# A change to a kernel

A Trainium2 kernel in raw Bass. Each change is traced through the code before it is run; then its result is given, and at the end why.

## The inputs

From the reference program:

~~~python
kernel_name = 'mk_sandwich_d1_jaxref_r4_ddaa05'
_drawn_inputs = setup_inputs
def setup_inputs(seed: int=0):
    np.random.seed(seed)
    _w = jnp.asarray
    def _L0_attn_setup():
        import jax, jax.numpy as jnp
        import numpy as np
        import math
        D_MODEL = 512
        N_HEADS = 16
        D_HEAD = 128
        BATCH = 2
        SEQ = 512
        key = jax.random.key(seed)
        ks = jax.random.split(key, 5)
        std = 0.02
        x = jax.random.normal(ks[0], (BATCH, SEQ, D_MODEL), dtype=jnp.float32)
        W_Q = std * jax.random.normal(ks[1], (N_HEADS, D_HEAD, D_MODEL), dtype=jnp.float32)
        W_K = std * jax.random.normal(ks[2], (N_HEADS, D_HEAD, D_MODEL), dtype=jnp.float32)
        W_V = std * jax.random.normal(ks[3], (N_HEADS, D_HEAD, D_MODEL), dtype=jnp.float32)
        W_O = std * jax.random.normal(ks[4], (N_HEADS, D_MODEL, D_HEAD), dtype=jnp.float32)
        return {'x': x, 'W_Q': W_Q, 'W_K': W_K, 'W_V': W_V, 'W_O': W_O}
    _L0_attn_in = _L0_attn_setup()
    def _L0_ffn_setup():
        import jax, jax.numpy as jnp
        import numpy as np
        D_MODEL = 512
        HIDDEN = int(2 * D_MODEL * 4 / 3)
        def ternary_quant(w):
            s = jnp.mean(jnp.abs(w))
            q = jnp.clip(jnp.round(w / s), -1.0, 1.0) * s
            return w + jax.lax.stop_gradient(q - w)
        key = jax.random.key(seed)
        k0, k1, k2, k3 = jax.random.split(key, 4)
        x = jax.random.normal(k0, (4, 1024, D_MODEL), dtype=jnp.float32)
        std_in = 1.0 / np.sqrt(D_MODEL)
        std_h = 1.0 / np.sqrt(HIDDEN)
        w1 = jax.random.uniform(k1, (HIDDEN, D_MODEL), jnp.float32, -std_in, std_in)
        w3 = jax.random.uniform(k2, (HIDDEN, D_MODEL), jnp.float32, -std_in, std_in)
        w2 = jax.random.uniform(k3, (D_MODEL, HIDDEN), jnp.float32, -std_h, std_h)
        return {'x': x, 'w1': w1, 'w3': w3, 'w2': w2}
    _L0_ffn_in = _L0_ffn_setup()
    _d = {'L0_attn_x': _L0_attn_in['x'], 'L0_attn_W_Q': _L0_attn_in['W_Q'], 'L0_attn_W_K': _L0_attn_in['W_K'], 'L0_attn_W_V': _L0_attn_in['W_V'], 'L0_attn_W_O': _L0_attn_in['W_O'], 'L0_ffn_w1': _L0_ffn_in['w1'], 'L0_ffn_w3': _L0_ffn_in['w3'], 'L0_ffn_w2': _L0_ffn_in['w2']}
    _x0 = _d['L0_attn_x']
    _d['L0_attn_x'] = jax.random.normal(jax.random.fold_in(jax.random.key(seed), 1), (2, 1024, 512), dtype=_x0.dtype)
    del _x0
    return _d
def setup_inputs(seed=0):
    import zlib
    import numpy as np
    out = dict(_drawn_inputs(seed))
    spreads = {}
    factors = {}
    for name, (base, spread) in spreads.items():
        noise = np.random.default_rng([zlib.crc32(name.encode()), seed]).standard_normal(out[name].shape)
        drawn = base * np.exp(spread * noise) if base else spread * noise
        out[name] = jnp.asarray(drawn.astype(out[name].dtype))
    for name, factor in factors.items():
        out[name] = (out[name] * factor).astype(out[name].dtype)
    return out
~~~

## The kernel

This version passes the check below. Parts that the changes do not touch are left out, as marked.

~~~python
from contextlib import ExitStack
import concourse.bass as bass
from concourse import mybir
ALU = mybir.AluOpType
ACT = mybir.ActivationFunctionType
AX = mybir.AxisListType
F32 = mybir.dt.float32
F32R = mybir.dt.float32r
BF16 = mybir.dt.bfloat16
P = 128
BATCH, SEQ, D = 2, 1024, 512
HEADS, E = 16, 128
HIDDEN = int(2 * D * 4 / 3)
C = D // P
QT = SEQ // P
TOK = BATCH * SEQ
XT = TOK // P
NH = BATCH * HEADS
BODY = 4
TURNS = (NH - BODY) // BODY
HALF = 512
MC = -(-HIDDEN // P)
G = TOK // HALF
GT = HALF // P
# ... lines 25 to 27 left out
EPS = 1e-5
WIDTH = [256, 256, 384, 512]
FILL = [0, 1, 2, 3, 4, 6, 8, 10]
FILLS = 12
# ... lines 32 to 38 stand in the diff
PROJ_HI = {"K0": 1, "K1": 2, "Q0": 3, "Q1": 4}
ACC_BANK = {"K0": 0, "O0": 1, "K1": 0, "PV1": 1, "O1": 0, "V0": 1, "O2": 0, "V1": 1, "O3": 0, "O4": 1,
            "PV0": 0, "O5": 1, "Q0": 0, "O6": 1, "Q1": 0, "O7": 1}
# ... lines 42 to 48 stand in the diff
TP_BEFORE = {("T7", 0): ("T6-", 0), ("T7", 1): ("T6-", 1), ("T0", 0): ("T7", 0), ("T1", 1): ("T7", 1),
             ("VA", 1): ("T1", 1), ("T2", 0): ("T0", 0), ("T3", 0): ("T2", 0), ("VB", 1): ("VA", 1),
             ("T4", 0): ("T3", 0), ("T4", 1): ("VB", 1), ("T5", 0): ("T4", 0), ("T5", 1): ("T4", 1),
# ... lines 52 to 61 stand in the diff
    def __init__(self, n, turn=None, steps=FULL, before=ACC_BEFORE):
        self.n, self.turn, self.steps, self.before = n, turn, steps, before
    def at(self, per_head, offset):
        fixed = per_head * self.n + offset
        return fixed if self.turn is None else self.turn * (BODY * per_head) + fixed
    def slot(self, n):
        return (self.n + n) % 2
def heads_of(eng):
    yield Head(0, steps=FIRST, before=ACC_BEFORE_FIRST)
# ... lines 71 to 76 left out
    yield Head(NH, steps=TAIL, before=ACC_BEFORE_TAIL)
def block_kernel(nc, x, wq, wk, wv, wo, w1, w3, w2, out):
    ctx = ExitStack()
    with ctx:
        def sem(name):
            return ctx.enter_context(nc.semaphore(name))
        R_COLS = 2 * C * TOK + 5 * 2 * C * E + 2 * 2 * SEQ + 2 * SEQ + 2 * 2 * SEQ + 2 * SEQ + 2 * QT * HALF
        F_COLS = 4 * 512 + 2 * SEQ + QT * D + SEQ
        with nc.sbuf_tensor("arena_late", [P, R_COLS], F32) as arena_late:
# ... lines 86 to 92 left out
        def at_column(which, first, *shape):
            n = 1
            for s in shape:
                n *= s
            assert first + n <= (F_COLS if which == "f" else R_COLS)
            a = {"r": arena_r, "late": arena_late, "f": arena_f}[which][:, first:first + n]
            names = "abcd"[:len(shape)]
            sizes = {names[i]: shape[i] for i in range(1, len(shape))}
            return a.rearrange(f"p ({' '.join(names)}) -> p {' '.join(names)}", **sizes)
# ... lines 102 to 110 left out
        w_k = take("r", "w_k", 2, C, E)
        w_v = take("r", "w_v", 2, C, E)
        w_q = take("r", "w_q", 2, C, E)
        w_o = take("r", "w_o", 2, 2, C * E)
        kt = take("r", "kt", 2, 2, SEQ)
        qt = take("r", "qt", 2, SEQ)
        v = take("r", "v", 2, 2, QT * E)
        zt = take("r", "zt", 2, SEQ)
        pt = take("r", "pt", 2, QT, HALF)
        raw_k, raw_v, raw_q, raw_o = (take("f", f"raw_{w}", D) for w in "kvqo")
# ... lines 121 to 127 stand in the diff
        w13t = at_column("r", 0, MC, 2, C, P)
        w2t = at_column("r", MC * 2 * D, MC, D)
# ... lines 130 to 137 stand in the diff
        x1nt = at_column("r", start["pt"], 2, C, HALF)
        spare = [first + k * HALF for first, last in ((start["kt"] + 2 * SEQ, start["v"]),
                                                      (start["v"] + 2 * SEQ, start["pt"]),
                                                      (start["pt"] + 2 * C * HALF, R_COLS))
                 for k in range((last - first) // HALF)]
# ... lines 143 to 151 stand in the diff
        varp = small[:, 40:42]
        rstd = small[:, 42:44]
        power = small[:, 44:45]
        totals = small[:, 48:51]
        scales = small[:, 51:54]
        above = small[:, 54:57]
        below = small[:, 57:60]
        squared = small[:, 71:72]
        abssum = small[:, 80:80 + PIECES]
        mv3 = small[:, 116:124].rearrange("p (a b) -> p a b", b=2)
        scaled3 = small[:, 124:128]
        rstd3 = small[:, 128:132]
# ... lines 164 to 169 stand in the diff
        identity_b = ctx.enter_context(nc.sbuf_tensor("identity_b", [P, P], BF16))
        mask = ctx.enter_context(nc.sbuf_tensor("mask", [P, P], BF16))
        score = [ctx.enter_context(nc.psum_tensor(f"score{i}", [P, SEQ], F32)) for i in range(2)]
        tp = [ctx.enter_context(nc.psum_tensor(f"tp{i}", [P, HALF], F32)) for i in range(2)]
        accum = [ctx.enter_context(nc.psum_tensor(f"accum{i}", [P, HALF], F32)) for i in range(2)]
# ... lines 175 to 181 stand in the diff
        s_xt, s_xhi, s_xlo = sem("s_xt"), sem("s_xhi"), sem("s_xlo")
        s_raw = {w: sem(f"s_raw_{w}") for w in "kvqo"}
        s_split_hi = {w: sem(f"s_split_hi_{w}") for w in "kvqo"}
        s_split = {w: sem(f"s_split_{w}") for w in "kvqo"}
        s_proj, s_projhi, s_projlo = sem("s_proj"), sem("s_projhi"), sem("s_projlo")
        s_vt, s_vhi, s_vlo = sem("s_vt"), sem("s_vhi"), sem("s_vlo")
        s_score, s_negmax, s_exp = sem("s_score"), sem("s_negmax"), sem("s_exp")
        s_rinv, s_norm = sem("s_rinv"), sem("s_norm")
        s_t, s_thi, s_tlo = sem("s_t"), sem("s_thi"), sem("s_tlo")
        s_pv, s_zhi, s_zlo = sem("s_pv"), sem("s_zhi"), sem("s_zlo")
        s_o = sem("s_o")
        s_sum = sem("s_sum")
        s_part = sem("s_part")
        s_accfree = sem("s_accfree")
        s_passed = [sem("s_passed_pool"), sem("s_passed_dve")]
# ... lines 197 to 203 stand in the diff
        s_stage = [sem(f"s_stage{i}") for i in range(2)]
        s_fbn, s_fvar, s_feps, s_frstd = sem("s_fbn"), sem("s_fvar"), sem("s_feps"), sem("s_frstd")
        s_y, s_x1 = sem("s_y"), sem("s_x1")
        s_x1n, s_x1t = sem("s_x1n"), sem("s_x1t")
        s_x1hi, s_x1lo = sem("s_x1hi"), sem("s_x1lo")
        s_now = sem("s_now")
        s_h, s_silu, s_gated, s_ghi, s_glo = (sem(f"s_{n}") for n in ("h", "silu", "gated", "ghi", "glo"))
        s_f = sem("s_f")
        s_obn, s_ovar, s_oeps, s_orstd = sem("s_obn"), sem("s_ovar"), sem("s_oeps"), sem("s_orstd")
        s_oscale = sem("s_oscale")
        s_oshift, s_onorm, s_fin, s_out = sem("s_oshift"), sem("s_onorm"), sem("s_fin"), sem("s_out")
# ... lines 215 to 219 left out
        def alone(eng, which):
            eng.sem_inc(s_passed[which], 1)
# ... lines 222 to 227 left out
        def pt_block(hilo, i, j0, n):
            q = slice(i % 4 * P, (i % 4 + 1) * P)
            js = list(range(j0, j0 + n))
            last = 4 * (i // 4) + 3
            runs = []
            if last in js and key_slot(i // 4, last) != last:
                js.remove(last)
                runs = [(last - j0, 1, pt[:, hilo, QT - 1:QT, q])]
# ... lines 236 to 241 stand in the diff
            return w2t[:, n - 2 * MC, :]
        def weight_of(n):
            return (n % 2, n // 2) if n < 2 * MC else (2, n - 2 * MC)
        def ternary_in_head(n, i, lag):
# ... lines 246 to 253 stand in the diff
            return (tp + accum)[j][:, :]
        @block.sync
        def _(sp):
            def load(w, src, head):
                dst = {"k": raw_k, "v": raw_v, "q": raw_q, "o": raw_o}[w]
# ... lines 259 to 270 stand in the diff
                b, half = (g + 1) // 2, (g + 1) % 2
                sp.dma_start(stage[j % 2][:, 0:1, :], running[bass.ds(b, 1), :, bass.ds(half * 4 + j, 1), :]
                             .rearrange("q p a d -> p q (a d)")).then_inc(s_stage[j % 2], 16)
# ... lines 274 to 282 stand in the diff
            load("v", wv, 0)
            load("q", wq, 0)
            load("o", wo, 0)
            for n in range(4, 12):
                load_x(n)
            sp.wait_ge(s_split["k"], 1)
            load("k", wk, 1)
            sp.wait_ge(s_split["v"], 1)
# ... lines 291 to 302 left out
            for h in heads_of(sp):
                last = h.turn is None
                if not (last and h.n + 2 > NH - 1):
                    sp.wait_ge(s_split["q"], h.at(1, 2))
                    load("q", wq, h.at(1, 2) % HEADS)
                if not (last and h.n + 3 > NH - 1):
                    sp.wait_ge(s_split["k"], h.at(1, 3))
                    load("k", wk, h.at(1, 3) % HEADS)
                    sp.wait_ge(s_split["v"], h.at(1, 3))
                    load("v", wv, h.at(1, 3) % HEADS)
                if h.n % BODY == 0 and not (last and h.n == 0):
                    quad = h.turn if h.turn is not None else QUADS - 1
                    b = bass.ds(h.turn // (HEADS // BODY), 1) if h.turn is not None else bass.ds(BATCH - 1, 1)
# ... lines 316 to 322 stand in the diff
                        if h.n == NH - 3 and i == 0:
                            load_tile(-1, 0)
                        if h.n == NH - 2 and i == 3:
                            sp.wait_ge(s_proj, 6 * (NH - 1) + PROJ["V1"])
# ... lines 327 to 332 stand in the diff
                if h.n % BODY == 0 and not (last and h.n == 0):
                    sp.wait_ge(s_sum, h.at(QT, 8))
                    sp.dma_start(running[b, :, 4:8, :].rearrange("b p i d -> p (b i) d"), acc[:, 4:8, :]
# ... lines 336 to 358 stand in the diff
            nc.gpsimd.memset(identity[:, :], 0.0).then_inc(s_mask, 1)
            nc.gpsimd.memset(mask[:, :], 0.0).then_inc(s_mask, 1)
            nc.gpsimd.memset(identity_b[:, :], 0.0).then_inc(s_mask, 1)
            nc.gpsimd.memset(power, -0.5).then_inc(s_mask, 1)
            for turn in range(TURNS):
                nc.gpsimd.memset(keep[:, turn:turn + 1], 0.0 if turn * BODY % HEADS == 0 else 1.0).then_inc(s_mask, 1)
            nc.gpsimd.memset(ones[:, :], 1.0).then_inc(s_const, 1)
            pool.wait_ge(s_mask, 4 + TURNS)
            for m in (identity, identity_b):
                nc.gpsimd.affine_select(out=m[:, :], in_=m[:, :], compare_op=ALU.not_equal, fill=1.0, base=0,
                                        pattern=[[-1, P]], channel_multiplier=1).then_inc(s_const, 1)
            nc.gpsimd.affine_select(out=mask[:, :], in_=mask[:, :], compare_op=ALU.is_ge, fill=MASKED, base=0,
# ... lines 371 to 413 stand in the diff
                alone(pool, 0)
                nc.gpsimd.tensor_scalar(varp[:, k:k + 1], mv[:, k, 1:2], EPS, None, ALU.add).then_inc(s_feps, 1)
                pool.wait_ge(s_feps, count)
                nc.gpsimd.tensor_tensor(rstd[:, k:k + 1], varp[:, k:k + 1], power, ALU.pow).then_inc(s_frstd, 1)
                pool.wait_ge(s_frstd, count)
                alone(pool, 0)
# ... lines 420 to 429 left out
            def second_step(g, j):
# ... lines 431 to 436 left out
                nc.gpsimd.tensor_scalar(x1n[:, j, :], x1_next[:, j, :], mv[:, 1, 0:1], rstd[:, 1:2],
                                        ALU.subtract, ALU.mult).then_inc(s_x1n, 1)
            for h in heads_of(pool):
# ... lines 440 to 443 left out
                    break
                fixed = h.turn is None
                for i in range(QT):
                    pool.wait_ge(s_rinv, h.at(QT, i + 1))
# ... lines 448 to 464 stand in the diff
                    if fixed and h.n == NH - 1:
                        if i in POOL_SECOND:
                            second_step(-1, POOL_SECOND[i])
                        if i in POOL_FIRST:
                            first_step(-1, POOL_FIRST[i])
                if fixed and h.n == 0:
                    pool.wait_ge(s_abs, PIECES)
# ... lines 472 to 512 left out
        def _(act):
            def x_hi(n):
                act.wait_ge(s_xt, n + 1)
                nc.scalar.activation(xnt_by_chunk[:, n // QT, 0, :, n % QT * P:(n % QT + 1) * P], tp[n % 2][:, :].rearrange("p (c q) -> p c q", c=C),
                                     ACT.Copy).then_inc(s_xhi, 1)
            def proj_hi(op, slot, count, hi_count, bank):
                half = slice(int(op[1]) * HALF, (int(op[1]) + 1) * HALF)
                act.wait_ge(s_proj, count)
                dst = kt[:, slot, 0, half] if op[0] == "K" else qt[:, 0, half]
                nc.scalar.activation(dst, accum[bank][:, :], ACT.Copy, scale=1.0 if op[0] == "K" else SCALE
                                     ).then_inc(s_projhi, 1)
            def v_hi(op, slot, count, bank):
# ... lines 525 to 530 stand in the diff
                if n >= WEIGH:
                    act.wait_ge(s_abs, n - WEIGH + 1)
                act.dma_start(weigh[:, n % WEIGH, :], (w1, w3, w2)[which][:, m, :]).then_inc(s_weigh[n % WEIGH], 16)
            def weigh_next(count):
                for _, n in zip(range(count), pieces):
# ... lines 536 to 538 left out
                    if WEIGH <= n + WEIGH - 1 < PIECES and n:
                        load_to_weigh(n + WEIGH - 1)
            for n in range(8):
                x_hi(n)
# ... lines 543 to 548 stand in the diff
            for n in range(8, 12):
                x_hi(n)
# ... lines 551 to 556 stand in the diff
                weigh_next(1)
            for n in range(12, XT):
                x_hi(n)
                weigh_next(1)
            def x1_hi(j, bank, count):
                act.wait_ge(s_x1t, count)
                nc.scalar.activation(x1nt[:, 0, :, j * P:(j + 1) * P], bank.rearrange("p (c q) -> p c q", c=C), ACT.Copy
                                     ).then_inc(s_x1hi, 1)
            for h in heads_of(act):
                for i, step in enumerate(h.steps):
                    if "S" in step:
                        act.wait_ge(s_negmax, h.at(QT, i + 1))
                        if i >= 2 or h.n > 0:
                            before = fill(h, i - 2, i - 2 >= 4) if i >= 2 else h.at(FILLS, (-2, 0)[i])
# ... lines 571 to 574 left out
                    for op in step:
# ... lines 576 to 583 left out
                        elif op[0] == "T":
# ... lines 585 to 589 left out
                            for f, (bank, j0, n) in enumerate(fills_of(op)):
                                act.wait_ge(s_t, h.at(FILLS, FILL[q] + 1 + f - (FILLS if q == 7 else 0)))
                                src = tp[bank][:, 0:n * P].rearrange("p (j q) -> p j q", q=P)
                                for k, (at, m, dst) in enumerate(pt_block(0, q, j0, n)):
                                    ins = nc.scalar.activation(dst, src[:, at:at + m, :], ACT.Copy)
# ... lines 595 to 600 stand in the diff
                at = lambda per, off: g * per + off
                for m in range(MC):
                    act.wait_ge(s_h, at(MC, m + 1))
# ... lines 604 to 609 stand in the diff
                            act.wait_ge(s_fin, at(GT, 0))
                        nc.scalar.activation(x1_now, x1_next, ACT.Copy).then_inc(s_now, 1)
                def normalise(j):
                    act.wait_ge(s_oshift, at(GT, j + 1))
                    if first:
                        act.wait_ge(s_part, 32 * QUADS)
                    else:
                        act.wait_ge(s_out, at(GT * 16, 0))
# ... lines 618 to 625 left out
            with act.Fori(1, G - 1) as g:
                group(g, False, True)
            group(G - 1, False, False)
        @block.vector
        def _(dve):
# ... lines 631 to 644 stand in the diff
                nc.vector.tensor_tensor(xnt_by_chunk[:, n // QT, 1, :, cols],
                                        tp[n % 2][:, :].rearrange("p (c q) -> p c q", c=C),
                                        f32(xnt_by_chunk[:, n // QT, 0, :, cols]), ALU.subtract).then_inc(s_xlo, 1)
            def proj_lo(op, slot, count, hi_count, bank):
                half = slice(int(op[1]) * HALF, (int(op[1]) + 1) * HALF)
                if op[0] == "V":
                    dve.wait_ge(s_proj, count)
                    nc.vector.tensor_copy(vt[:, half], accum[bank][:, :]).then_inc(s_projlo, 1)
                    return
                dve.wait_ge(s_projhi, hi_count)
                if op[0] == "K":
                    nc.vector.tensor_tensor(kt[:, slot, 1, half], accum[bank][:, :], f32(kt[:, slot, 0, half]),
                                            ALU.subtract).then_inc(s_projlo, 1)
                else:
                    nc.vector.scalar_tensor_tensor(qt[:, 1, half], accum[bank][:, :], SCALE, f32(qt[:, 0, half]),
                                                   ALU.mult, ALU.subtract).then_inc(s_projlo, 1)
            def v_lo(op, slot, count, bank):
                half = slice(HALF * (op == "VB"), HALF * (op == "VB") + HALF)
# ... lines 663 to 682 stand in the diff
            v_lo("VA", 0, 1, 0)
# ... lines 684 to 693 stand in the diff
                dve.wait_ge(s_o, h.at(QT, i + 1 - QT))
                if (h.n - 1) % BODY == 0 and i == 0:
                    dve.wait_ge(s_accfree, h.turn + 1 if h.turn is not None else QUADS)
                if h.turn is not None and h.n == 1:
                    nc.vector.scalar_tensor_tensor(acc[:, i, :], acc[:, i, :], keep[:, bass.ds(h.turn, 1)],
                                                   accum[ACC_BANK[f"O{i}"]][:, :], ALU.mult, ALU.add).then_inc(s_sum, 1)
                else:
                    nc.vector.tensor_tensor(acc[:, i, :], accum[ACC_BANK[f"O{i}"]][:, :], acc[:, i, :], ALU.add
                                            ).then_inc(s_sum, 1)
# ... lines 703 to 709 stand in the diff
                dve.wait_ge(s_fbn, count)
                alone(dve, 1)
                nc.vector.bn_aggr(mv[:, k, :], stats[:, k, :]).then_inc(s_fvar, 1)
            def first_stats(g, j):
                dve.wait_ge(s_stage[j % 2], g * 64 + (64 + 32 + 32 * (j // 2)))
                statistics(0, stage[j % 2][:, 0, :], g * (2 * GT) + (2 * (GT + j) + 1))
            def second_stats(g, j):
                dve.wait_ge(s_x1, g * GT + (GT + j + 1))
                if j or not isinstance(g, int) or g >= 0:
                    dve.wait_ge(s_x1n, g * GT + (GT + j))
                statistics(1, x1_next[:, j, :], g * (2 * GT) + (2 * (GT + j) + 2))
# ... lines 721 to 725 left out
            for h in heads_of(dve):
                for i, step in enumerate(h.steps):
# ... lines 728 to 736 left out
                    for op in step:
# ... lines 738 to 747 left out
                        elif op[0] == "T":
                            q = tile_of(op)
                            for f, (bank, j0, n) in enumerate(fills_of(op)):
                                dve.wait_ge(s_thi, h.at(FILLS, FILL[q] + 1 + f - (FILLS if q == 7 else 0)))
                                src = tp[bank][:, 0:n * P].rearrange("p (j q) -> p j q", q=P)
                                for (at, m, hi), (_, _, lo) in zip(pt_block(0, q, j0, n), pt_block(1, q, j0, n)):
                                    ins = nc.vector.tensor_tensor(lo, src[:, at:at + m, :], f32(hi), ALU.subtract)
# ... lines 755 to 781 left out
            def group(g, first, more):
                at = lambda per, off: g * per + off
                for m in range(MC):
                    dve.wait_ge(s_silu, at(MC, m + 1))
                    if m or not first:
                        dve.wait_ge(s_glo, at(MC, m))
                    nc.vector.scalar_tensor_tensor(ghid, score[m % 2][:, HALF:2 * HALF], scales[:, 1:2], gate,
                                                   ALU.mult, ALU.mult).then_inc(s_gated, 1)
# ... lines 790 to 803 stand in the diff
                            x1_lo(k, x1_bank(k), at(GT, GT + k + 1))
                    dve.wait_ge(s_f, at(GT, j + 1))
                    nc.vector.bn_stats(stats3[:, j, :], ff_bank(j)).then_inc(s_obn, 1)
                    dve.wait_ge(s_obn, at(GT, j + 1))
                    alone(dve, 1)
                    nc.vector.bn_aggr(mv3[:, j, :], stats3[:, j, :]).then_inc(s_ovar, 1)
# ... lines 810 to 814 left out
        def _(pe):
            pe.wait_ge(s_const, 4)
            def x_transpose(n, free):
                pe.wait_ge(s_xn, n + 1)
# ... lines 819 to 825 stand in the diff
                first = int(op[1]) * HALF
                w = {"K": w_k, "V": w_v, "Q": w_q}[op[0]]
                for c in range(C):
                    for k, (a, b) in enumerate(((0, 0), (0, 1), (1, 0))):
                        ins = nc.tensor.matmul(accum[bank][:, :], w[:, a, c, :],
                                               xnt_flat[:, x_columns(batch, b, c, first, HALF)],
                                               start=(c == 0 and k == 0), stop=(c == C - 1 and k == 2))
                ins.then_inc(s_proj, 1)
            def v_transpose(op, bank):
                base = 4 * (op == "VB")
                for j in range(4):
                    ins = nc.tensor.transpose(tp[bank][:, j * P:(j + 1) * P], vt[:, (base + j) * P:(base + j + 1) * P],
# ... lines 838 to 873 left out
            def tp_free(h, op, bank):
# ... lines 875 to 877 left out
                was, _ = TP_BEFORE[op, bank]
# ... lines 879 to 886 left out
            def scores(h, i):
# ... lines 888 to 893 left out
                dst, slot = score[i % 2], h.slot(0)
# ... lines 895 to 902 left out
            def p_transpose(h, op):
                q = tile_of(op)
                pe.wait_ge(s_norm, h.at(QT, q + 1 - (QT if q == 7 else 0)))
                for bank, j0, n in fills_of(op):
                    tp_free(h, op, bank)
                    for j in range(n):
                        ins = nc.tensor.transpose(tp[bank][:, j * P:(j + 1) * P],
                                                  probs[:, q % 2, (j0 + j) * P:(j0 + j + 1) * P], identity[:, :])
                    ins.then_inc(s_t, 1)
            def values(h, op):
                group = int(op[2])
                slot = h.slot(-1 if group else 0)
# ... lines 915 to 918 left out
                dst = accum[ACC_BANK[op]]
                tiles = 4 * group + 4
                for j in range(tiles):
                    first = max(0, j - 4 * group)
                    q = slice(min(first, 2) * P, HALF)
                    for n, (a, b) in enumerate(((0, 0), (0, 1), (1, 0))):
                        ins = nc.tensor.matmul(dst[:, q], v[:, slot, a, j * P:(j + 1) * P],
# ... lines 926 to 928 left out
            def output(h, i):
                slot = h.slot(-1)
# ... lines 931 to 935 left out
                for n, (a, b) in enumerate(((0, 0), (0, 1), (1, 0))):
                    ins = nc.tensor.matmul(accum[ACC_BANK[f"O{i}"]][:, :], zt[:, a, i * P:(i + 1) * P],
                                           w_o[:, slot, b, :], start=(n == 0), stop=(n == 2))
                ins.then_inc(s_o, 1)
            def x1_transpose(j, count, bank, free):
                pe.wait_ge(s_x1n, count)
                pe.wait_ge(*free)
                for c in range(C):
                    ins = nc.tensor.transpose(bank[:, c * P:(c + 1) * P], x1n[:, j, c * P:(c + 1) * P], identity[:, :])
# ... lines 945 to 980 left out
            def group(g, first, more):
                at = lambda per, off: g * per + off
                for m in range(MC):
# ... lines 984 to 989 left out
                    for w in range(2):
                        for c in range(C):
                            for b in range(2):
                                ins = nc.tensor.matmul(score[m % 2][:, w * HALF:(w + 1) * HALF], w13t[:, m, w, c, :],
# ... lines 994 to 996 left out
                for j in range(GT):
# ... lines 998 to 1001 left out
                    for m in range(MC):
# ... lines 1003 to 1006 left out
                        for a in range(2):
                            ins = nc.tensor.matmul(ff_bank(j), gt[a][m][:, j * P:(j + 1) * P], w2t[:, m, :],
# ... lines 1009 to 1027 left out
    w2 = np.pad(a["L0_ffn_w2"].T, ((0, MC * P - HIDDEN), (0, 0))).reshape(MC, P, D)
# ... lines 1029 to 1045 left out
~~~

## The check

Each version is built for the chip and then run in the instruction-level simulator with its race detector on. The run must end, and the outputs must be finite and agree with the reference within bounds. A version can fail by a data race, a semaphore race, a deadlock, NaN or inf, wrong values, a read of memory that it has not written, or a refusal by the build. The simulator fills memory that was never written with NaN and refuses most reads of bytes that still belong to an earlier tile. The race detector takes semaphore waits and drains, with what follows from them, as order. Queue order serves between TensorE's matmuls and transposes, except in the row-tile case below; on another engine it does not order a compute instruction's write after an earlier compute instruction's read, whatever the distance. It also counts as data races, when nothing orders them, two engines on one PSUM bank and 32-partition quadrant, reads included; two matmuls from different row tiles of one tiling mode into one bank and quadrant; and two Pool instructions in which different Q7 cores both read or both write the same 16 partitions, the cores being counted from each operand's start partition. A wait on an engine's compute instruction covers its earlier compute instructions. Most reads of SBUF or PSUM bytes last written under another tensor's name are refused, padding included.

## Change 1, to the kernel above

~~~diff
--- before.py
+++ after.py
@@ -32,7 +32,7 @@
 FULL = [["S", "K0", "T7", "O"], ["S", "K1", "PV1", "T0", "O"], ["S", "T1", "V0", "O"], ["S", "T2", "V1", "VA", "O", "T3"],
         ["S", "VB", "O"], ["S", "PV0", "T4", "O"], ["S", "Q0", "T5", "O"], ["S", "Q1", "T6", "O"]]
 FIRST = [[op for op in s if op not in ("T7", "PV1", "O")] for s in FULL]
-MEANS = [["S", "M"] + FULL[0][1:]] + FULL[1:]
+MEANS = [FULL[0] + ["M"]] + FULL[1:]
 LAST = [[op for op in s if op[0] not in "KVQ"] for s in FULL]
 TAIL = [["T7", "O"], ["O"], ["PV1", "O"], ["X0", "O"], ["X1", "O"], ["X2", "O"], ["X3", "O"], ["O"]]
 PROJ = {"K0": 1, "K1": 2, "V0": 3, "V1": 4, "Q0": 5, "Q1": 6}
@@ -42,7 +42,7 @@
 ACC_BEFORE = {"K0": "Q1-", "O0": "O7-", "K1": "K0", "PV1": "O0", "O1": "K1", "V0": "PV1", "O2": "O1", "V1": "V0",
               "O3": "O2", "O4": "V1", "PV0": "O3", "O5": "O4", "Q0": "PV0", "O6": "O5", "Q1": "Q0", "O7": "O6"}
 ACC_BEFORE_FIRST = {"K0": "Q1-", "K1": "K0", "V0": "Q1-", "V1": "V0", "PV0": "K1", "Q0": "PV0", "Q1": "Q0"}
-ACC_BEFORE_MEANS = {**ACC_BEFORE, "M": "Q1-", "K0": "M"}
+ACC_BEFORE_MEANS = {**ACC_BEFORE, "M": "K0", "K1": "M"}
 ACC_BEFORE_LAST = {**ACC_BEFORE, "O1": "Q1-", "O4": "PV1"}
 ACC_BEFORE_TAIL = {"O0": "O7-", "O1": "PV0-", "PV1": "O0", "O2": "O1", "O3": "O2", "O4": "PV1", "O5": "O4",
                    "O6": "O5", "O7": "O6"}
@@ -52,10 +52,11 @@
              ("T6", 0): ("T5", 0), ("T6", 1): ("T5", 1)}
 PIECES = 3 * MC
 TERNARY = NH - 3
+LATE = 2 * QT - 1
 DVE_FIRST, POOL_FIRST = ({2 * j + k: j for j in range(GT)} for k in (0, 1))
 DVE_SECOND, POOL_SECOND = ({2 * j + k: j for j in range(GT)} for k in (2, 3))
-CHUNK_FIRST, CHUNK_SECOND = ({2 * j + k: j for j in range(GT)} for k in (2, 4))
-LATE = (NH - TERNARY) * QT - 1
+CHUNK_FIRST, CHUNK_SECOND = ({2 * j + k: j for j in range(GT)} for k in (1, 3))
+NX = 8
 WEIGH = 8
 ONE_BANK = {"T0": 0, "T1": 1, "T2": 0, "T3": 0, "VA": 1, "VB": 1}
 class Head:
@@ -121,7 +122,6 @@
         probs = take("f", "probs", 2, SEQ)
         acc = take("f", "acc", QT, D)
         vt = take("f", "vt", SEQ)
-        xin = probs.rearrange("p a (b d) -> p (a b) d", d=D)
         xnt_flat = xnt.rearrange("p a b s -> p (a b s)")
         xnt_by_chunk = xnt.rearrange("p a b (c s) -> p a b c s", c=C)
         weigh = acc
@@ -130,8 +130,9 @@
         w2t_end = MC * 3 * D
         assert w2t_end <= start["w_v"]
         extra = ctx.enter_context(nc.sbuf_tensor("extra", [P, 6 * D], F32)).rearrange("p (a b) -> p a b", b=D)
-        is_less = [extra[:, 0, :], extra[:, 1, :]]
-        wraw = [extra[:, 2, :], extra[:, 3, :]]
+        xin = [at_column("f", start["probs"] + k * D, D) for k in range(4)] + [extra[:, k, :] for k in range(4)]
+        is_less = [extra[:, 0, :], extra[:, 1, :], raw_v, raw_o]
+        wraw = [extra[:, 2, :], extra[:, 3, :], raw_k, raw_q]
         stage = [extra[:, 4:6, :], at_column("late", start["w_v"], 2, D)]
         x1_next = at_column("late", start["kt"], GT, D)
         x1n = at_column("late", start["v"], GT, D)
@@ -143,9 +144,9 @@
         gt = [[at_column("r", spare[2 * m + a], HALF) for m in range(MC)] for a in range(2)]
         x1_now = at_column("f", start["probs"], GT, D)
         fin = at_column("f", start["acc"], GT, D)
-        gate = raw_o
+        gate = at_column("f", start["vt"] + D, D)
         ghid = at_column("f", start["vt"], D)
-        small = ctx.enter_context(nc.sbuf_tensor("small", [P, 176], F32))
+        small = ctx.enter_context(nc.sbuf_tensor("small", [P, 256], F32))
         negmax, rowsum, rinv = small[:, 0:8], small[:, 8:16], small[:, 16:24]
         stats = small[:, 24:36].rearrange("p (a b) -> p a b", b=6)
         mv = small[:, 36:40].rearrange("p (a b) -> p a b", b=2)
@@ -164,6 +165,9 @@
         factor3 = small[:, 132:136]
         shift3 = small[:, 136:140]
         stats3 = small[:, 150:174].rearrange("p (a b) -> p a b", b=6)
+        stats_x = small[:, 174:174 + 6 * NX].rearrange("p (a b) -> p a b", b=6)
+        mv_x = small[:, 222:222 + 2 * NX].rearrange("p (a b) -> p a b", b=2)
+        varp_x, rstd_x = small[:, 238:238 + NX], small[:, 246:246 + NX]
         keep = small[:, 140:140 + TURNS]
         identity = ctx.enter_context(nc.sbuf_tensor("identity", [P, P], F32))
         ones = ctx.enter_context(nc.sbuf_tensor("ones", [P, P], F32))
@@ -175,7 +179,7 @@
         running = nc.dram_tensor("running", [BATCH, P, QT, D], F32, kind="Internal").ap()
         s_const = sem("s_const")
         s_mask = sem("s_mask")
-        s_xin = [sem(f"s_xin{i}") for i in range(4)]
+        s_xin = [sem(f"s_xin{i}") for i in range(NX)]
         s_bn, s_var = sem("s_bn"), sem("s_var")
         s_eps, s_rstd = sem("s_eps"), sem("s_rstd")
         s_xn = sem("s_xn")
@@ -197,7 +201,7 @@
         s_ptzero = sem("s_ptzero")
         s_weigh = [sem(f"s_weigh{i}") for i in range(WEIGH)]
         s_acczero = sem("s_acczero")
-        s_w = [sem(f"s_w{i}") for i in range(2)]
+        s_w = [sem(f"s_w{i}") for i in range(4)]
         s_abs = sem("s_abs")
         s_tot, s_mean, s_thr = sem("s_tot"), sem("s_mean"), sem("s_thr")
         s_less, s_tern = sem("s_less"), sem("s_tern")
@@ -236,6 +240,22 @@
             return [(js[0] - j0, len(js), pt[:, hilo, js[0]:js[0] + len(js), q])] + runs
         def x_columns(batch, hilo, c, first, n):
             return bass.ds(batch * (2 * C * SEQ) + ((hilo * C + c) * SEQ + first), n)
+        def splits_at(h, i):
+            left = NH - 1 - h.n if h.turn is None else NH
+            if i == 0 and left >= 1:
+                yield "q", h.at(1, 2), h.at(16, 32), h.at(6, 6)
+            if i == 2 and left >= 2:
+                yield "k", h.at(1, 3), h.at(16, 48), h.at(6, 8)
+            if i == 4 and left >= 2:
+                yield "v", h.at(1, 3), h.at(16, 48), h.at(6, 10)
+            if i == 6 and left >= 0:
+                yield ("o", h.slot(0)), h.at(1, 1), h.at(16, 16), None
+        def weight_parts(w):
+            raw = {"k": raw_k, "v": raw_v, "q": raw_q, "o": raw_o}[w[0]]
+            dst = {"k": w_k, "v": w_v, "q": w_q}.get(w[0])
+            if dst is None:
+                return raw, w_o[:, w[1], 0, :], w_o[:, w[1], 1, :]
+            return [raw] + [dst[:, p, :, :].rearrange("p c e -> p (c e)") for p in range(2)]
         def ternary_place(n):
             if n < 2 * MC:
                 return w13t[:, n // 2, n % 2, :, :].rearrange("p c h -> p (c h)")
@@ -246,8 +266,13 @@
             k = (n - TERNARY) * QT + i - 1 - lag
             return [k] if 0 <= k < LATE else []
         def ternary_in_group(m, lag):
-            k = LATE + m - lag
-            return [k] if LATE <= k < PIECES else []
+            k = LATE + 2 * (m - lag)
+            return [n for n in (k, k + 1) if LATE <= n < PIECES]
+        def piece_slot(n):
+            return n % 2 if n < LATE else (n - LATE) % 4
+        def slot_use(n):
+            uses = [k for k in range(n + 1) if piece_slot(k) == piece_slot(n)]
+            return len(uses), uses[-2] if len(uses) > 1 else None
         def x1_bank(j):
             return score[(j // 2 + 1) % 2][:, j % 2 * HALF:(j % 2 + 1) * HALF]
         def ff_bank(j):
@@ -259,12 +284,16 @@
                 sp.dma_start(dst, src[head]).then_inc(s_raw[w], 16)
             def load_weight(n):
                 which, m = weight_of(n)
-                if n >= 2:
-                    sp.wait_ge(s_tern, n - 1)
-                sp.dma_start(wraw[n % 2], (w1, w3, w2)[which][:, m, :]).then_inc(s_w[n % 2], 16)
+                slot, before = piece_slot(n), slot_use(n)[1]
+                if before is not None:
+                    sp.wait_ge(s_tern, before + 1)
+                elif slot >= 2:
+                    sp.wait_ge(s_split["k" if slot == 2 else "q"], NH)
+                sp.dma_start(wraw[slot], (w1, w3, w2)[which][:, m, :]).then_inc(s_w[slot], 16)
             def loads_at(n, i):
                 k = (n - TERNARY) * QT + i
-                return (0, 1) if k == 0 else () if k == 1 else (k - 1, k) if i == 0 else (k,)
+                at = (0, 1) if k == 0 else () if k == 1 else (k - 1, k) if i == 0 else (k,)
+                return [p for p in at if p < LATE]
             def load_tile(g, j):
                 if j >= 2:
                     sp.wait_ge(s_x1, g * GT + (GT + j - 1))
@@ -274,9 +303,9 @@
                 sp.dma_start(stage[j % 2][:, 1, :], x[bass.ds(g * HALF + (HALF + j * P), P), :]
                              ).then_inc(s_stage[j % 2], 16)
             def load_x(n):
-                if n >= 4:
-                    sp.wait_ge(s_xt, n - 3)
-                sp.dma_start(xin[:, n % 4, :], x[n * P:(n + 1) * P, :]).then_inc(s_xin[n % 4], 16)
+                if n >= NX:
+                    sp.wait_ge(s_xt, n - NX + 1)
+                sp.dma_start(xin[n % NX], x[n * P:(n + 1) * P, :]).then_inc(s_xin[n % NX], 16)
             for n in range(4):
                 load_x(n)
             load("k", wk, 0)
@@ -316,7 +345,7 @@
                     sp.wait_ge(s_sum, h.at(QT, 4))
                     sp.dma_start(running[b, :, 0:4, :].rearrange("b p i d -> p (b i) d"), acc[:, 0:4, :]
                                  ).then_inc(s_part, 16)
-                if last and h.n >= TERNARY and h.n < NH:
+                if last and TERNARY <= h.n < NH:
                     for i in range(QT if h.n == NH - 1 else QT - 1):
                         for n in loads_at(h.n, i):
                             load_weight(n)
@@ -327,6 +356,9 @@
                             load_tile(-1, 1)
                         if h.n == NH - 1 and i in (2, 4):
                             load_tile(-1, i // 2 + 1)
+                        if h.n == NH - 1 and i == QT - 1:
+                            for n in range(LATE, LATE + 4):
+                                load_weight(n)
                 if not (last and h.n + 1 > NH - 1):
                     sp.wait_ge(s_split["o"], h.at(1, 1))
                     load("o", wo, h.at(1, 1) % HEADS)
@@ -336,23 +368,19 @@
                                  ).then_inc(s_part, 16)
                     sp.wait_ge(s_part, 32 * (quad + 1) if last else h.turn * 32 + 32)
                     sp.sem_inc(s_accfree, 1)
-            def store(g):
-                for j in range(GT):
-                    sp.wait_ge(s_fin, g * GT + (j + 1))
-                    sp.dma_start(out[bass.ds(g * HALF + j * P, P), :], fin[:, j, :]).then_inc(s_out, 16)
             load_tile(0, 0)
             load_tile(0, 1)
-            tiles = {LATE + 5: 2, LATE + 7: 3}
-            for n in range(LATE + 1, PIECES):
+            tiles = {LATE + 6: 2, LATE + 10: 3}
+            for n in range(LATE + 4, PIECES):
                 load_weight(n)
                 if n in tiles:
                     load_tile(0, tiles[n])
-            store(0)
             with sp.Fori(1, G - 1) as g:
                 for j in range(GT):
                     load_tile(g, j)
-                store(g)
-            store(G - 1)
+            for j in range(GT):
+                sp.wait_ge(s_fin, (G - 1) * GT + (j + 1))
+                sp.dma_start(out[bass.ds((G - 1) * HALF + j * P, P), :], fin[:, j, :]).then_inc(s_out, 16)
             sp.wait_ge(s_out, 16 * G * GT)
         @block.gpsimd
         def _(pool):
@@ -371,43 +399,42 @@
                                     pattern=[[-1, P]], channel_multiplier=1).then_inc(s_const, 1)
             def rsqrt(n):
                 pool.wait_ge(s_var, n + 1)
-                nc.gpsimd.tensor_scalar(varp[:, n % 2:n % 2 + 1], mv[:, n % 2, 1:2], EPS, None, ALU.add
-                                        ).then_inc(s_eps, 1)
+                k = n % NX
+                nc.gpsimd.tensor_scalar(varp_x[:, k:k + 1], mv_x[:, k, 1:2], EPS, None, ALU.add).then_inc(s_eps, 1)
                 pool.wait_ge(s_eps, n + 1)
-                nc.gpsimd.tensor_tensor(rstd[:, n % 2:n % 2 + 1], varp[:, n % 2:n % 2 + 1], power, ALU.pow
-                                        ).then_inc(s_rstd, 1)
-            def split(w, raw_count, count):
-                raw = {"k": raw_k, "v": raw_v, "q": raw_q, "o": raw_o}[w[0]]
-                dst = {"k": w_k, "v": w_v, "q": w_q}.get(w[0])
-                hi, lo = ((w_o[:, w[1], p, :] for p in range(2)) if dst is None
-                          else (dst[:, p, :, :].rearrange("p c e -> p (c e)") for p in range(2)))
-                pool.wait_ge(s_raw[w[0]], raw_count)
-                alone(pool, 0)
-                nc.gpsimd.tensor_copy(hi, raw).then_inc(s_split_hi[w[0]], 1)
+                nc.gpsimd.tensor_tensor(rstd_x[:, k:k + 1], varp_x[:, k:k + 1], power, ALU.pow).then_inc(s_rstd, 1)
+            def split(w, count):
+                raw, hi, lo = weight_parts(w)
                 pool.wait_ge(s_split_hi[w[0]], count)
+                if not isinstance(count, int):
+                    alone(pool, 0)
                 nc.gpsimd.tensor_tensor(lo, raw, f32(hi), ALU.subtract).then_inc(s_split[w[0]], 1)
-            for n in range(8):
+            def x_norm(n):
+                pool.wait_ge(s_rstd, n + 1)
+                k = n % NX
+                nc.gpsimd.tensor_scalar(xin[n % NX], xin[n % NX], mv_x[:, k, 0:1], rstd_x[:, k:k + 1],
+                                        ALU.subtract, ALU.mult).then_inc(s_xn, 1)
+            for n in range(XT):
+                if n == 8:
+                    split("k", 1)
+                    split("v", 1)
+                if n == 10:
+                    split("q", 1)
                 rsqrt(n)
-                if n == 2:
-                    split("k", 16, 1)
-                if n == 4:
-                    split("v", 16, 1)
-                if n == 6:
-                    split("q", 16, 1)
-            for n in range(8, XT):
-                rsqrt(n)
-            pool.wait_ge(s_proj, 2)
-            split("k", 32, 2)
-            pool.wait_ge(s_proj, 4)
-            split("v", 32, 2)
+                x_norm(n)
+            split("k", 2)
+            split("v", 2)
             def less(n):
                 if n == 0:
                     pool.wait_ge(s_thr, 4)
-                pool.wait_ge(s_w[n % 2], 16 * (n // 2 + 1))
-                if n >= 2:
-                    pool.wait_ge(s_tern, n - 1)
+                slot, (use, before) = piece_slot(n), slot_use(n)
+                pool.wait_ge(s_w[slot], 16 * use)
+                if before is not None:
+                    pool.wait_ge(s_tern, before + 1)
+                elif slot >= 2:
+                    pool.wait_ge(s_split["v" if slot == 2 else "o"], NH)
                 w = weight_of(n)[0]
-                nc.gpsimd.tensor_scalar(is_less[n % 2], wraw[n % 2], below[:, w:w + 1], None, ALU.is_lt
+                nc.gpsimd.tensor_scalar(is_less[slot], wraw[slot], below[:, w:w + 1], None, ALU.is_lt
                                         ).then_inc(s_less, 1)
             def tile_rsqrt(k, count):
                 pool.wait_ge(s_fvar, count)
@@ -448,17 +475,8 @@
                     alone(pool, 0)
                     pr = probs[:, i % 2, 0:(i + 1) * P]
                     nc.gpsimd.tensor_scalar(pr, pr, rinv[:, i:i + 1], 1.0, ALU.mult, ALU.mult).then_inc(s_norm, 1)
-                    if i == 0 and not (fixed and h.n + 1 > NH - 1):
-                        pool.wait_ge(s_proj, h.at(6, 6))
-                        split("q", h.at(16, 32), h.at(1, 2))
-                    if i == 2 and not (fixed and h.n + 2 > NH - 1):
-                        pool.wait_ge(s_proj, h.at(6, 8))
-                        split("k", h.at(16, 48), h.at(1, 3))
-                    if i == 4 and not (fixed and h.n + 2 > NH - 1):
-                        pool.wait_ge(s_proj, h.at(6, 10))
-                        split("v", h.at(16, 48), h.at(1, 3))
-                    if i == 6:
-                        split(("o", h.slot(0)), h.at(16, 16), h.at(1, 1))
+                    for w, count, _, _ in splits_at(h, i):
+                        split(w, count)
                     if fixed and h.n >= TERNARY:
                         for n in ternary_in_head(h.n, i, 0):
                             less(n)
@@ -525,6 +543,12 @@
                 half = slice(HALF * (op == "VB"), HALF * (op == "VB") + HALF)
                 act.wait_ge(s_vt, count)
                 nc.scalar.activation(v[:, slot, 0, half], tp[bank][:, :], ACT.Copy).then_inc(s_vhi, 1)
+            def split_hi(w, raw_count, proj_count):
+                act.wait_ge(s_raw[w[0]], raw_count)
+                if proj_count is not None:
+                    act.wait_ge(s_proj, proj_count)
+                raw, hi, _ = weight_parts(w)
+                nc.scalar.activation(hi, raw, ACT.Copy).then_inc(s_split_hi[w[0]], 1)
             pieces = iter(range(PIECES))
             def load_to_weigh(n):
                 which, m = (n // MC, n % MC)
@@ -543,6 +567,8 @@
                 if n == 3:
                     for k in range(WEIGH):
                         load_to_weigh(k)
+                if n in (2, 4, 6):
+                    split_hi("kvq"[n // 2 - 1], 16, None)
             for n, op in enumerate(("K0", "K1")):
                 proj_hi(op, 0, PROJ[op], PROJ_HI[op], n % 2)
                 weigh_next(1)
@@ -551,6 +577,8 @@
                 weigh_next(1)
             v_hi("VA", 0, 1, 0)
             v_hi("VB", 0, 2, 1)
+            split_hi("k", 32, 2)
+            split_hi("v", 32, 4)
             weigh_next(1)
             for n, op in enumerate(("Q0", "Q1")):
                 proj_hi(op, 0, PROJ[op], PROJ_HI[op], n % 2)
@@ -595,6 +623,9 @@
                                 ins.then_inc(s_thi, 1)
                         elif op[0] == "X":
                             x1_hi(tile_of(op), tp[tile_of(op) % 2][:, :], tile_of(op) + 1)
+                    if "S" in step:
+                        for w, _, raw_count, proj_count in splits_at(h, i):
+                            split_hi(w, raw_count, proj_count)
                     if h.n == 0:
                         weigh_next(3)
             def group(g, first, more):
@@ -604,6 +635,11 @@
                     nc.scalar.activation(gate, score[m % 2][:, 0:HALF], ACT.Silu, scale=scales[:, 0:1]).then_inc(s_silu, 1)
                     act.wait_ge(s_gated, at(MC, m + 1))
                     nc.scalar.activation(gt[0][m], ghid, ACT.Copy).then_inc(s_ghi, 1)
+                    if m == 1 and not first:
+                        for j in range(GT):
+                            act.wait_ge(s_fin, at(GT, j + 1 - GT))
+                            act.dma_start(out[bass.ds(g * HALF + (j * P - HALF), P), :], fin[:, j, :]
+                                          ).then_inc(s_out, 16)
                     if m == 0:
                         act.wait_ge(s_x1n, at(GT, GT))
                         if not first:
@@ -631,14 +667,11 @@
             nc.vector.memset(f32(pt[:, :, QT - 1, 2 * P:3 * P]), 0.0).then_inc(s_ptzero, 1)
             dve.sem_inc(s_sum, QT)
             def x_stats(n):
-                dve.wait_ge(s_xin[n % 4], 16 * (n // 4 + 1))
-                nc.vector.bn_stats(stats[:, n % 2, :], xin[:, n % 4, :]).then_inc(s_bn, 1)
+                k = n % NX
+                dve.wait_ge(s_xin[k], 16 * (n // NX + 1))
+                nc.vector.bn_stats(stats_x[:, k, :], xin[n % NX]).then_inc(s_bn, 1)
                 dve.wait_ge(s_bn, n + 1)
-                nc.vector.bn_aggr(mv[:, n % 2, :], stats[:, n % 2, :]).then_inc(s_var, 1)
-            def x_norm(n):
-                dve.wait_ge(s_rstd, n + 1)
-                nc.vector.tensor_scalar(xin[:, n % 4, :], xin[:, n % 4, :], mv[:, n % 2, 0:1],
-                                        rstd[:, n % 2:n % 2 + 1], ALU.subtract, ALU.mult).then_inc(s_xn, 1)
+                nc.vector.bn_aggr(mv_x[:, k, :], stats_x[:, k, :]).then_inc(s_var, 1)
             def x_lo(n):
                 dve.wait_ge(s_xhi, n + 1)
                 cols = slice(n % QT * P, (n % QT + 1) * P)
@@ -663,20 +696,16 @@
                 dve.wait_ge(s_vhi, count)
                 nc.vector.tensor_tensor(v[:, slot, 1, half], tp[bank][:, :], f32(v[:, slot, 0, half]),
                                         ALU.subtract).then_inc(s_vlo, 1)
-            x_stats(0)
-            x_stats(1)
+            for n in range(4):
+                x_stats(n)
             for n in range(8):
-                x_norm(n)
-                if n < 6:
-                    x_stats(n + 2)
-                if n:
-                    x_lo(n - 1)
-            x_lo(7)
+                if n < 4:
+                    x_stats(n + 4)
+                x_lo(n)
             x_stats(8)
             x_stats(9)
             for n, op in enumerate(("K0", "K1", "V0", "V1")):
                 proj_lo(op, 0, PROJ[op], PROJ_HI.get(op), n % 2)
-                x_norm(8 + n)
                 x_stats(10 + n)
             for n in range(8, 12):
                 x_lo(n)
@@ -684,10 +713,7 @@
             v_lo("VB", 0, 2, 1)
             for n, op in enumerate(("Q0", "Q1")):
                 proj_lo(op, 0, PROJ[op], PROJ_HI[op], n % 2)
-                x_norm(12 + n)
                 x_stats(14 + n)
-            x_norm(14)
-            x_norm(15)
             for n in range(12, XT):
                 x_lo(n)
             def add_out(h, i):
@@ -703,7 +729,8 @@
             def ternary(n):
                 dve.wait_ge(s_less, n + 1)
                 w = weight_of(n)[0]
-                nc.vector.scalar_tensor_tensor(ternary_place(n), wraw[n % 2], above[:, w:w + 1], is_less[n % 2],
+                slot = piece_slot(n)
+                nc.vector.scalar_tensor_tensor(ternary_place(n), wraw[slot], above[:, w:w + 1], is_less[slot],
                                                ALU.is_gt, ALU.subtract).then_inc(s_tern, 1)
             def statistics(k, src, count):
                 nc.vector.bn_stats(stats[:, k, :], src).then_inc(s_fbn, 1)
@@ -790,14 +817,12 @@
                     if first:
                         for n in ternary_in_group(m, 1):
                             ternary(n)
-                    if more and m in CHUNK_SECOND and m < MC - 1:
+                    if more and m in CHUNK_SECOND:
                         second_stats(g, CHUNK_SECOND[m])
                     if more and m in CHUNK_FIRST:
                         first_stats(g, CHUNK_FIRST[m])
                     dve.wait_ge(s_ghi, at(MC, m + 1))
                     nc.vector.tensor_tensor(gt[1][m], ghid, f32(gt[0][m]), ALU.subtract).then_inc(s_glo, 1)
-                if more:
-                    second_stats(g, CHUNK_SECOND[MC - 1])
                 for j in range(GT):
                     if more and j < 2:
                         for k in (2 * j, 2 * j + 1):
@@ -819,7 +844,7 @@
                 if free:
                     pe.wait_ge(*free)
                 for c in range(C):
-                    ins = nc.tensor.transpose(tp[n % 2][:, c * P:(c + 1) * P], xin[:, n % 4, c * P:(c + 1) * P],
+                    ins = nc.tensor.transpose(tp[n % 2][:, c * P:(c + 1) * P], xin[n % NX][:, c * P:(c + 1) * P],
                                               identity[:, :])
                 ins.then_inc(s_xt, 1)
             def project(op, batch, bank):
~~~

### Trace

1. Hunks in order.
- `MEANS` moves "M" from after "S" to the end of step 0. `ACC_BEFORE_MEANS` becomes "M": "K0", "K1": "M".
- `LATE` goes from 23 to 15. `CHUNK_FIRST` becomes m = 1,3,5,7 and `CHUNK_SECOND` m = 3,5,7,9. `NX = 8`.
- `xin` becomes eight slots, four in probs and four in `extra`. `is_less`/`wraw` gain slots in raw_v, raw_o, raw_k, raw_q. `gate` moves to the second half of vt.
- `small` grows to 256 columns for `stats_x`, `mv_x`, `varp_x`, `rstd_x`. `s_xin` has 8 semaphores and `s_w` 4.
- `splits_at` and `weight_parts` are new. The hi half of each weight split moves from Pool to ACT, and x normalisation moves from DVE to Pool.
- `ternary_in_group` yields two pieces per m. `piece_slot` and `slot_use` choose slots, used by `load_weight`, `less` and `ternary`.
- The out stores of groups 0 to 2 move from SP to ACT at m == 1.
- The tail `second_stats` after the m loop goes.

2. Space. HIDDEN = 1365, so MC = 11 and PIECES = 33. In `small`, stats_x is 174..222, mv_x 222..238, varp_x 238..246, rstd_x 246..254. stats3 ends at 174, keep is 140..147 and abssum 80..113, so nothing overlaps. Growth is 320 bytes a partition. gate is vt columns 512..1024, and ghid is 0..512.

3. x slots. Does reuse race? `load_x(8)` waits s_xt 1, and PE transposed tile 0 after s_xn 1. `x_stats(8)` waits s_xin[0] >= 32. That wait carries s_xt 1, s_xn 1, s_rstd 1 and s_var 1. So writes to stats_x[0] and mv_x[0] follow the old bn_aggr read and the old Pool read. rstd_x[0] is rewritten after s_var 9, which follows s_xn 1. Tile 15 uses slot 7 in the same way. The two DMAs on one s_xin are never in flight together.

4. Startup order. Pool at n == 8 needs s_split_hi k 1 and v 1, which ACT makes after x_hi(2) and x_hi(4). Pool needs x_norm(7), hence x_stats(7), which DVE issues before x_lo(3). No PE projection stands in that chain. x_stats(10) follows `proj_lo` K0, whose weights were split before rsqrt(8). The q split comes before rsqrt(10), hence before x_stats(14), which follows Q0. No cycle shows. Lines 291 to 302 are left out. x tiles 12 to 15 already had to be loaded before the second k split in the old order, where Pool did it after rsqrt(15). That remains so.

5. Second split. ACT runs `split_hi("k", 32, 2)`: raw k 32 is loaded after s_split k 1, and s_proj 2 says that K0 and K1 have read w_k. v waits s_proj 4. Pool waits s_split_hi before the lo, so it inherits the projection order.

6. Splits in heads. At head 0, i == 0: q has count 2, raw 32, proj 6. At i == 2: k has count 3, raw 48, proj 8 (K1 of step 1). At i == 4: v has proj 10 (V1 of step 3). At i == 6: o has count 1, raw 16 and no s_proj wait.
Is w_o's slot still read by output(h-2)? ACT has waited s_negmax of this head, after a score matmul issued after those outputs, and matmuls complete in order. Reuse of raw_o waits s_split o. Totals are k 2+30, v 2+30, q 1+31, o 32, each equal to NH.

7. Does Pool blocking on ACT close a cycle? Pool at i waits for ACT's end of step i. The T ops on ACT by then are T7 of the previous head (i=0), T0 and T1 (i=2), T2 and T3 (i=4), T4 already past at i=5, and T5 at i=6 (T6 comes in step 7). Each needs a norm that Pool issued before its split. T3, in step 3, needs norm 3, and Pool's split at 2 is over by then. No cycle. ACT copying SBUF fp32 into the rounded format is a legal ScalarE write, as with kt. `alone` moves too, and no printed line waits on s_passed.

8. M. K0 and M share bank 0; K1 is next on that bank and names M as predecessor. O0 is on bank 1. The helper that turns names into waits is left out. As printed, the table chains K0, M, K1 in issue order. Thresholds are needed by less(0) at i == 1 in head 29, after step 0, so if the MEANS head is 29 or earlier the order holds.

9. Ternary in heads. Pieces 0..14: Pool does 14 at head 30, i = 7, and a lag of one puts DVE at head 31, i = 0. SP loads 14 at head 30, i = 6, waiting s_tern 13, which is piece 12, tern at the same step. `loads_at` drops 15 and up in head 31. At i = 7, pieces 15..18 load: slot 0 waits s_tern 15, slot 1 s_tern 14, slot 2 s_split k 32, slot 3 s_split q 32.

10. Group 0. Slot uses: piece 15 is the ninth on slot 0 (wait 144), 16 the eighth on slot 1 (128), 17 and 18 the first (16). is_less slots 2 and 3 wait s_split v and o at 32. Raw buffers are read by ACT before Pool's s_split, so both readers are covered. Pool's pieces run 15,16 at m=0 up to 31,32 at m=8; DVE's run one m later, ending at m=9.
Deadlock? load 21 waits s_tern 18 (DVE m=2) and serves Pool m=3. Tile 2 then waits s_x1 5 (Pool m=1). Tile 3, after load 25, waits s_x1 6 (Pool m=3), and load 26 serves m=5. Each wait points backwards.

11. Does PE at m have pieces 2m and 2m+1? m=7 needs 15, made by DVE at m=1; m=10 needs 20 and 21, by m=4. The PE waits at lines 984 to 989 are left out. A per-m wait fits; a wait for 22 before m = 0 would hang, and a wait for LATE alone would not by itself cover pieces 15 and up. The printed lines show neither. Piece 15 lies at columns 7680..8192, and pieces 16 to 31 overwrite batch 1 and piece 32 a part of w_k, read by then.

12. Chunks. Statistics counts run first 0 (m=1), second 0 then first 1 (m=3), up to second 3 (m=9): the same alternation. Dropping the tail call loses nothing, since 9 is under MC.

13. Stores. Group g at m=1 waits s_fin 4g-3..4g and writes rows from (g-1)*512. `normalise` waits s_out 64g, all issued earlier by ACT. SP adds group 3's four after s_fin 13, past ACT's first wait for s_out 192, and the total of 256 matches. x1_now's copy at m=0 already waited s_fin 4g.

14. Weighing. No printed line gives a fault. The riskiest new accesses are slots 2 and 3 in the raw buffers, closed by `sp.wait_ge(s_split["k" if slot == 2 else "q"], NH)` and its Pool twin. The remaining doubt is in left-out PE waits on s_tern and the M helper. The forecast is a pass.

Verdict before the run: it passes the check (chance of passing: 80 in 100).

### Result

The version failed with a data race.

~~~text
RaceCondition: Single-core race (core 0)
WRITE(arena_late) without proper synchronization with prior op READ(arena_late) which is DVE instruction #1635, but this WRITE is only synchronized with DVE instructions through #1632. The current op is SDMA packets on HWDGE queue of SP (qSPDynamicHW) engines 0,1,2,3,4,5,6,7,8,9,10,11,12,13,14,15 (#211 on engine 0).
Prior Instruction I-4038 : DVE BNStats wait:S[s_stage1]>=128 out=[dt.float32@small_set+24:[[256, 128], [1, 6]]] in=[dt.float32@arena_late_set+17408:[[41984, 128], [1, 512]]]  update:S[s_fbn]++1
Current Instruction I-344 :  SP DMACopy out=[dt.float32@arena_late_set+17408:[[41984, 128], [1, 512]], R64[SP_bcreg0_lo:SP_bcreg0_hi]] in=[dt.float32@running_set:R[SP_tmp_342][[4096, 128], [1, 512]], R64[SP_bcreg0_lo:SP_bcreg0_hi]] queue=qSPDynamicHW mode=Copy oob_is_err=True cce_op=AluOpType.bypass single_packet=False ant_dge_precooked=True  update:S[s_stage1]+=16
~~~

## Trying a fix

The current operation is SP's `load_tile(1, 1)` writing `stage[1]`. The prior one, DVE #1635, is `first_stats(0, 3)` reading that buffer after `s_stage1` reached 128. `load_tile` waits on `s_x1` only for j >= 2. The first two tiles of a group relied on `store(g)`, whose `s_fin` waits followed all reads. The change removed `store(0)` and the loop's `store(g)` from SP. Its last weight load, piece 32, waits `s_tern` 29, for piece 28 in DVE's m = 7; that likely is #1632, with the read later in the same m. Each tile must wait for the last user of its buffer: `s_x1` 4g+3 for j = 0 and 4g+4 for j = 1. The existing formula gives both, so the stores can stay on ACT. Group -1 has no earlier user.

~~~diff
--- before.py
+++ after.py
@@ -296,5 +296,5 @@
                 return [p for p in at if p < LATE]
             def load_tile(g, j):
-                if j >= 2:
+                if j >= 2 or not isinstance(g, int) or g >= 0:
                     sp.wait_ge(s_x1, g * GT + (GT + j - 1))
                 b, half = (g + 1) // 2, (g + 1) % 2
~~~

`load_tile(1, 1)` now waits `s_x1` 8, raised by Pool after the statistics and its own use of tile 3; `load_tile(1, 0)` waits 7. The same holds in later groups. No deadlock shows: waits 3 and 4 for group 0 are met in head 31, and each later wait names a tile already loaded. The remaining risk lies in later groups, where left-out Pool, PE or DVE lines may also have leaned on SP's old `s_fin` waits. Chance of passing: 85 in 100.

The patched version passed the check.

The pass confirms that the missing `s_x1` wait was the fault and that no second one stood behind it in this check; the patched version was not run on a chip. The patch cures the fault and leaves the stores on ACT. It gives up only loads issued before their slot was free.

"Group -1 has no earlier user" is false of the memory: `stage[1]` lies over `w_v`. Nor did group 0's first two tiles rely on a `store`; they precede `store(0)`. That Pool raises `s_x1` only after its own use of a stage tile rests on the body of `first_step`, which is left out; the `s_x1` waits for j >= 2 already lean on it.

## Why change 1 failed

The rule is the check's: a DMA write into a buffer must be ordered, by semaphore waits or drains and what follows from them, after the last compute instructions that read the bytes it overwrites. Before the change, SP's `s_fin` waits inside the stores gave that path to the first two loads of each loop trip.

A chip could be harmed, depending on timing: by the Trainium skill's pages on SBUF and on DMA, nothing else orders the DMA after DVE's read. In the failing version SP at g=2 has only `s_x1` >= 10 from `load_tile(1, 3)`, so two loads could also share `s_stage[1]` in flight (not run).

The trace in hindsight. Step 13 went wrong. It followed the moved stores through `s_fin`, `s_out` and row numbers on ACT, but never listed what SP lost with `store(0)` and `store(g)`: its only wait for a whole group to finish. Step 12 checked that the statistics counts alternate, not that the buffer they read stays intact. Step 10 checked `load_tile` only for j=2 and 3 of group 0, and only for deadlock, although `stage` has two slots.

Taking `for j in range(GT): load_tile(g, j)` at g=1 and asking, for j=0 and 1, which wait covers the previous tile in the slot would have shown the race from printed lines before any run. So the sentence "No printed line gives a fault" in step 14 was false as well.

The other recounted values, such as waits 144 and 128 for pieces 15 and 16 and `s_tern` 18 for piece 21, agree with the code. Step 14 ranked the raw-buffer slots as the riskiest access, but the reused `stage` slots were riskier.

To carry over. When stores or other work leave an engine's queue, list every wait that leaves with them. Then check each later operation there, including the first ones of the next loop trip, for order after the last users of the bytes that it touches, whether from its own wait or from one that still stands earlier.
